# A change to a kernel

A Trainium2 kernel in raw Bass. Each change is traced through the code before it is run; then its result is given, and at the end why.

## The inputs

From the reference program:

~~~python
kernel_name = 'mk_vit_tower_d2_tok_img256_r4_c4d653'
~~~

The reference program's inputs, by name, type and shape:

~~~text
x: float32 [128, 1, 64, 64]
L0_tok_W: float32 [7, 64]
L0_tok_b: float32 [64]
L0_attn_Wk: float32 [64, 64]
L0_attn_bk: float32 [64]
L0_attn_Wq: float32 [64, 64]
L0_attn_bq: float32 [64]
L0_attn_Wv: float32 [64, 64]
L0_attn_bv: float32 [64]
L0_attn_Wr: float32 [64, 64]
L0_attn_br: float32 [64]
L0_ffn_gate_w: float32 [64, 16]
L0_ffn_gate_b: float32 [16]
L0_ffn_w1: float32 [16, 64, 128]
L0_ffn_w2: float32 [16, 64, 128]
L0_ffn_w3: float32 [16, 128, 64]
L1_attn_wqv_w: float32 [1536, 64]
L1_attn_wqv_b: float32 [1536]
L1_attn_wk: float32 [8, 64]
L1_attn_fanin_w: float32 [64, 64]
L1_attn_fanin_b: float32 [64]
L1_ffn_route_id: int32 [64]
L1_ffn_Wi: float32 [128, 64]
L1_ffn_bi: float32 [128]
L1_ffn_Wr: float32 [2, 16, 128, 128]
L1_ffn_br: float32 [2, 16, 128]
L1_ffn_Ws: float32 [2, 1, 128, 128]
L1_ffn_bs: float32 [2, 1, 128]
L1_ffn_Wo: float32 [64, 128]
L1_ffn_bo: float32 [64]
~~~

## The kernel

This version passes the check below. Parts that the changes do not touch are left out, as marked.

~~~python
from contextlib import ExitStack
import numpy as np
import concourse.bass as bass
from concourse import mybir
F32 = mybir.dt.float32
F16 = mybir.dt.float16
I32 = mybir.dt.int32
ALU = mybir.AluOpType
ACT = mybir.ActivationFunctionType
AX = mybir.AxisListType
P = 128
IMGS = 128
S = 64
D = 64
PAIRS = IMGS // 2
HEADS = 8
EXPERTS = 16
HID = 128
EPS = 1e-5
G4 = PAIRS // 4
# ... lines 21 to 25 left out
W_SCALE = 64.0
LO_SCALE = 2048.0
KA = 96
QK = HEADS * D
# ... lines 30 to 35 left out
def resize_rows(n, to=8):
    scale = n / to
# ... lines 38 to 77 left out
def build(nc, a, out, scratch):
    with ExitStack() as ctx:
# ... lines 80 to 84 left out
        xn = sb("xn", [P, PAIRS + 8, D])
        big = sb("big", [P, PAIRS * D])
        big2 = sb("big2", [P, 2 * EXPERTS * (HID + 1)])
        ident = sb("ident", [P, P])
        stat = sb("stat", [P, 6, PAIRS])
# ... lines 90 to 121 left out
        gst = sb("gst", [P, 7, 4])
        disp = sb("disp", [P, 2, 4, 8, EXPERTS])
        gT = sb("gT", [P, 2, 512])
        eye2 = sb("eye2", [P, D])
        yw = sb("yw", [P, 2, 512])
        hid = absd0[:, 0:2048].rearrange("p (a n) -> p a n", a=4)
        silu = absd0[:, 2048:3072].rearrange("p (a n) -> p a n", a=2)
        acc = absd0[:, 4096:5120].rearrange("p (a n) -> p a n", a=2)
        wqv = sb("wqv", [KA, 3 * QK])
        fan = sb("fan", [KA, D])
        wk_diag = sb("wk_diag", [KA, HEADS, D])
        pick = sb("pick", [P, 8, P], F16)
        neg_eye = sb("neg_eye", [P, P], F16)
# ... lines 135 to 137 left out
        xs1 = sb("xs1", [P, 2 * D])
        xT1 = sb("xT1", [KA, 2, P])
        xTq = sb("xTq", [KA, P])
        qk = sb("qk", [P, 2, 2, QK], F16)
# ... lines 142 to 150 left out
        attk = sb("attk", [P, HEADS, S])
        attq = sb("attq", [P, 4, P])
        vf = sb("vf", [P, 2, 2, 4, D])
# ... lines 154 to 157 left out
        wc = big2[:, 0:2 * EXPERTS * (HID + 1)].rearrange("p (l e n) -> p l e n", l=2, e=EXPERTS)
        ws = sb("ws", [HID, 2, HID + 1])
# ... lines 160 to 167 left out
        ps = [pp[:, i, :] for i in range(8)]
        x_in = [sem(f"x_in{k}") for k in range(4)]
        tok_in = sem("tok_in")
        attn_in = sem("attn_in")
# ... lines 172 to 180 left out
        ln_step = [sem(f"ln_step{k}") for k in range(4)]
        ln_sd = [sem(f"ln_sd{k}") for k in range(4)]
        xn_ready = [sem(f"xn_ready{k}") for k in range(4)]
        h_ready = [sem(f"h_ready{k}") for k in range(4)]
        x_all = big2[:, 0:PAIRS * D].rearrange("p (n j) -> p n j", j=64)
# ... lines 186 to 192 stand in the diff
            "out_ps", "out_sb")}
        moe_in = sem("moe_in")
        w12_in = sem("w12_in")
        w12_ready = sem("w12_ready")
        pads = sem("pads")
        C = {n: sem("c_" + n) for n in (
            "xs", "xT_ps", "xT_sb", "xh", "xl", "logit_ps", "logit_sb", "gate", "gap", "tanh", "disp",
            "gT_ps", "gT", "gb0", "gb1", "gb2", "gb3", "h1_ps", "h2_ps", "silu", "hid", "y_ps", "yw", "acc", "fin_ps", "sum", "eye2")}
        l1_in = sem("l1_in")
        X = {n: sem("d_" + n) for n in (
            "xs", "wk_in", "consts", "xT_ps", "xT_sb", "xTq", "q_ps", "k_ps", "qlo_ps", "klo_ps", "half", "tb0", "tb1",
            "diffD", "diffA", "red", "abs", "tree", "pooled", "e_ps", "esum", "et_ps", "etaken", "spread0", "spread1", "exp", "zr", "attk", "attq_ps", "attq",
            "o_ps", "tanh", "y", "yT_ps", "yT", "fan_ps", "hx", "sum", "vb_ps", "vb", "vf_ps", "vf")}
        mlp_in = sem("mlp_in")
        wc_ready = sem("wc_ready")
# ... lines 208 to 210 left out
        def layernorm_dve(dve, k):
            step = ln_step[k]
            total, mean, var, sd, r, t = (stat[:, n, :] for n in range(6))
            x = xn[:, 0:PAIRS, :]
            sq = big[:].rearrange("p (n d) -> p n d", d=D)
            dve.tensor_reduce(total, h[:], AX.X, ALU.add).then_inc(step, 1)
            dve.wait_ge(step, 1)
            dve.tensor_scalar(mean, total, 1.0 / D, None, ALU.mult).then_inc(step, 1)
            dve.wait_ge(step, 2)
            dve.tensor_tensor(x, h[:], mean.unsqueeze(2).to_broadcast([P, PAIRS, D]), ALU.subtract).then_inc(step, 1)
            dve.wait_ge(step, 3)
            dve.tensor_tensor(sq, x, x, ALU.mult).then_inc(step, 1)
            dve.wait_ge(step, 4)
            dve.tensor_reduce(total, sq, AX.X, ALU.add).then_inc(step, 1)
            dve.wait_ge(step, 5)
            dve.tensor_scalar(var, total, 1.0 / D, EPS, ALU.mult, ALU.add).then_inc(step, 1)
            dve.wait_ge(ln_sd[k], 1)
            dve.reciprocal(r, sd).then_inc(step, 1)
            dve.wait_ge(step, 7)
            dve.tensor_tensor(t, r, r, ALU.mult).then_inc(step, 1)
            dve.wait_ge(step, 8)
            dve.tensor_tensor(t, t, var, ALU.mult).then_inc(step, 1)
            dve.wait_ge(step, 9)
            dve.tensor_scalar(t, t, -0.5, 1.5, ALU.mult, ALU.add).then_inc(step, 1)
            dve.wait_ge(step, 10)
            dve.tensor_tensor(r, r, t, ALU.mult).then_inc(step, 1)
            dve.wait_ge(step, 11)
            dve.tensor_tensor(x, x, r.unsqueeze(2).to_broadcast([P, PAIRS, D]), ALU.mult).then_inc(xn_ready[k], 1)
# ... lines 239 to 244 stand in the diff
            at = slice(size * c, size * c + size)
            total, mean, var, sd, r, t = (stat[:, k, at] for k in range(6))
            x = xn[:, at, :]
            wide = [P, size, D]
            dve.wait_ge(X["sum"], size * c + size)
            dve.tensor_reduce(total, h[:, at, :], AX.X, ALU.add).then_inc(step, 1)
            dve.wait_ge(step, n + 1)
            dve.tensor_scalar(mean, total, 1.0 / D, None, ALU.mult).then_inc(step, 1)
            dve.wait_ge(step, n + 2)
            dve.tensor_tensor(x, h[:, at, :], mean.unsqueeze(2).to_broadcast(wide), ALU.subtract).then_inc(step, 1)
# ... lines 255 to 271 left out
            dve.tensor_tensor(r, r, t, ALU.mult).then_inc(step, 1)
            yield
            dve.wait_ge(step, n + 11)
            dve.tensor_tensor(x, x, r.unsqueeze(2).to_broadcast(wide), ALU.mult).then_inc(xn_ready[3], 1)
            yield
        def select_weights(eng, g, js, done):
            if g >= 3:
                eng.wait_ge(M["h2"], 4 * (g - 2))
            for j in js:
                r = eng.value_load(route[0:1, 4 * g + j:4 * g + j + 1], min_val=0, max_val=EXPERTS - 1)
                op = eng.tensor_copy(wsel[g % 3][:, :, j, :].unsqueeze(2), wc[:, :, bass.ds(r, 1), :])
            op.then_inc(M[done], 1)
# ... lines 284 to 290 stand in the diff
        w12_f = big2[:, 0:PAIRS * D].rearrange("p (w e n) -> p w e n", w=2, e=EXPERTS)
        @block.sync
        def _(sp):
            for k in range(4):
                sp.dma_start(x_all[:, 16 * k:16 * k + 16, :], a["x_rows"][:, 16 * k:16 * k + 16, :]).then_inc(x_in[k], 16)
            sp.dma_start(ident[:], a["c_ident"]).then_inc(attn_in, 16)
            sp.dma_start(same_head[:], a["c_head"]).then_inc(attn_in, 16)
            sp.wait_ge(zeroed, 1)
            for b in range(2):
                at = slice(64 * b, 64 * b + 64)
                sp.dma_start(wk_bd[at, at], a["wk0_t"]).then_inc(attn_in, 16)
                sp.dma_start(wqv_bd[at, 0, at], a["wq0_t"]).then_inc(attn_in, 16)
                sp.dma_start(wqv_bd[at, 1, at], a["wv0_t"]).then_inc(attn_in, 16)
                sp.dma_start(wr_bd[at, at], a["wr0_t"]).then_inc(attn_in, 16)
                sp.dma_start(bk2[at, :], a["L0_attn_bk"].unsqueeze(1)).then_inc(attn_in, 16)
# ... lines 306 to 311 stand in the diff
                sp.dma_start(rows[u], tok_rows[:, u, :]).then_inc(tok_out, 16)
            sp.wait_ge(tok_out, 16 * 8)
            sp.dma_start(h[:], scratch.rearrange("(n m) d -> m n d", m=P)).then_inc(h_in, 16)
            sp.wait_ge(rowed_ps, 4)
# ... lines 316 to 330 stand in the diff
            sp.dma_start(wi[0:D, :], a["wi_t"]).then_inc(mlp_in, 16)
            sp.dma_start(wi[D:D + 1, :], a["L1_ffn_bi"].unsqueeze(0)).then_inc(mlp_in, 16)
            sp.wait_ge(w12_ready, 2)
            sp.dma_start(wc, a["wrb_t"]).then_inc(mlp_in, 16)
# ... lines 335 to 340 stand in the diff
                    if not (first and k < 4):
                        sp.wait_ge(C["yw"], 8 * g + k - 3)
                    sp.dma_start(gB[0:64, k % 4, :],
# ... lines 344 to 355 stand in the diff
                for kind in range(2):
                    for part in range(2):
                        if b == 0:
                            sp.wait_ge(X["half"], 4 * p + 2 * kind + part + 1)
                        for half in range(2):
                            src = qk[64 * b + 32 * half:64 * b + 32 * half + 32, kind, part, :]
                            to = slice(64 * kind + 32 * part, 64 * kind + 32 * part + 32)
                            dst = blocks[to, b, :, half, :] if kind == 0 else blocks[to, b, half, :, :]
                            sp.dma_start(dst, src.unsqueeze(1).to_broadcast([32, 2, QK])).then_inc(X[f"tb{b}"], 16)
            def spread(p, odd, b, j, first):
                if j == 0:
                    sp.wait_ge(X["red"], ND * (2 * p + b) + 8)
                else:
                    sp.wait_ge(X["red"], ND * (2 * p + b + 1))
                    sp.wait_ge(X["pooled"], 2 * p + b + 1)
                    sp.wait_ge(X["etaken"], p + 1)
                if not first:
# ... lines 373 to 380 stand in the diff
                    for j in range(2):
                        for b in range(2):
# ... lines 383 to 392 stand in the diff
                    pair(2 * i + odd, odd, 4, bass.ds(2 * i + odd + 2, 1))
            for j in range(2):
                for b in range(2):
                    spread(PAIRS - 1, 1, b, j, False)
            sp.wait_ge(X["tb0"], FILL * (PAIRS + 1))
            sp.wait_ge(X["xs"], 16 * (PAIRS + 2))
            for g in range(G4):
# ... lines 400 to 402 left out
            sp.wait_ge(M["out"], 16 * G4)
        @block.tensor
        def _(pe):
# ... lines 406 to 512 left out
            def moe_weights(g, b):
                pe.wait_ge(C["disp"], 3 * g + 3)
                for j in range(4):
                    mm = pe.transpose(ps[7][:, P * j:P * j + P], disp[:, b, j, :, :].rearrange("p c e -> p (c e)"), ident[:])
                mm.then_inc(C["gT_ps"], 1)
            def moe_down(n, k, first):
                pe.wait_ge(C["hid"], 2 * n + 2)
                if not first:
                    pe.wait_ge(C["yw"], n - 1)
# ... lines 522 to 525 left out
            def moe_sum(g, b, turned):
                pe.wait_ge(C["acc"], 7 * (g + 1))
                pe.wait_ge(C["xT_sb"], turned)
                pe.wait_ge(C["xh"], turned)
                pe.wait_ge(C["xl"], turned)
# ... lines 531 to 537 stand in the diff
                    n = 8 * g + k
                    for e in range(2):
                        if not (first and k == 0):
                            pe.wait_ge(C["silu"], 2 * n + e - 1)
                        pe.matmul(ps[e], w12_hi[:, 0, 2 * k + e, :], x2[:, b, :], start=True, stop=False)
                        pe.matmul(ps[e], w12_lo[:, 0, 2 * k + e, :], x2[:, b, :], start=False, stop=True).then_inc(C["h1_ps"], 1)
                        if not (first and k == 0):
                            pe.wait_ge(C["hid"], 2 * n + e - 1)
                        pe.matmul(ps[2 + e], w12_hi[:, 1, 2 * k + e, :], x2[:, b, :], start=True, stop=False)
# ... lines 547 to 552 stand in the diff
                        moe_turn(g + 1)
                    if k == 2:
                        pe.wait_ge(C["gT"], g + 1)
                        moe_gate(g + 1)
                        if not first:
                            moe_sum(g - 1, 1 - b, g + 2)
                    if k == 7:
                        moe_weights(g + 1, 1 - b)
            moe_turn(0)
            moe_gate(0)
# ... lines 563 to 596 stand in the diff
                    pe.wait_ge(X["attq"], p - 1)
                pe.matmul(ps[6], xT1[:, odd, :], wqv[:, 2 * QK:3 * QK], start=True, stop=True).then_inc(X["vb_ps"], 1)
            def values_f(p, odd):
                pe.wait_ge(X["vb"], p + 1)
                for image in range(2):
                    for half in range(2):
                        w = wqv[:, QK:2 * QK].rearrange("k (n o d) -> k n o d", o=2, d=D)[:, :, half, :]
# ... lines 604 to 606 left out
            def turn_attn(p):
                pe.wait_ge(X["attk"], p + 1)
# ... lines 609 to 685 left out
            def pair(q, odd, at):
# ... lines 687 to 717 left out
                if at >= 1:
# ... lines 719 to 729 stand in the diff
                for odd in range(2):
                    pair(2 * i + odd, odd, 4)
            last = PAIRS - 1
# ... lines 733 to 736 left out
            pe.wait_ge(X["sum"], last - 1)
            sum_e(last, False, False)
            turn_e(last)
            pe.wait_ge(X["etaken"], PAIRS)
# ... lines 741 to 806 left out
        def _(act):
# ... lines 808 to 838 left out
            for g in range(G8):
# ... lines 840 to 842 left out
                for b in range(2):
                    half = slice(64 * b, 64 * b + 64)
# ... lines 845 to 860 left out
            def moe_x(g, b):
                act.wait_ge(C["xT_ps"], g + 1)
                act.wait_ge(C["logit_ps"], g)
                nc.scalar.copy(xT4[0:D, :], ps[6][0:D, :]).then_inc(C["xT_sb"], 1)
                nc.scalar.copy(x2[0:D, b, :], ps[6][0:D, :]).then_inc(C["xh"], 1)
            def moe_weights(g, b, at):
                act.wait_ge(C["gT_ps"], g + 1)
                if at >= 1:
                    act.wait_ge(C["yw"], 8 * (g - 1))
                nc.scalar.copy(gT[:, b, :], ps[7]).then_inc(C["gT"], 1)
            def spread_gates(g, b, k, first):
                if not (first and k < 4):
# ... lines 873 to 908 stand in the diff
                for image in range(2):
                    at = slice(64 * image, 64 * image + 64)
                    nc.scalar.copy(xTq[0:D, at].rearrange("d (i x t) -> d x i t", i=2, x=4),
                                   ps[7][0:D, at].rearrange("d (x i t) -> d x i t", x=4, i=2)).then_inc(X["xTq"], 1)
            def high_q(p, first):
                act.wait_ge(X["q_ps"], p + 1)
                if not first:
                    act.wait_ge(X["tb0"], FILL * p)
                    act.wait_ge(X["tb1"], FILL * p)
                nc.scalar.activation(qk[:, 0, 0, :], ps[6], ACT.Copy, scale=1.0 / LO_SCALE).then_inc(X["half"], 1)
            def high_k(p):
                act.wait_ge(X["k_ps"], p + 1)
                nc.scalar.activation(qk[:, 1, 0, :], ps[6], ACT.Copy, scale=1.0 / LO_SCALE).then_inc(X["half"], 1)
# ... lines 922 to 927 stand in the diff
                    act.wait_ge(X["o_ps"], p - 1)
                nc.scalar.copy(vb[:, odd].rearrange("p h d -> p (h d)"), ps[6]).then_inc(X["vb"], 1)
            def values_f(p, odd):
                act.wait_ge(X["vf_ps"], p + 1)
                nc.scalar.copy(vf[:, odd].rearrange("p i n d -> p (i n d)"), ps[6]).then_inc(X["vf"], 1)
# ... lines 933 to 977 left out
            def pair(q, odd, at):
# ... lines 979 to 1015 left out
                    exponentials(q - 1, 2, at == 1)
# ... lines 1017 to 1028 stand in the diff
                for odd in range(2):
                    pair(2 * i + odd, odd, 4)
            last = PAIRS - 1
# ... lines 1032 to 1036 left out
            def root(c):
                act.wait_ge(ln_step[3], 11 * c + 6)
# ... lines 1039 to 1076 left out
        def _(dve):
# ... lines 1078 to 1086 left out
            for t in (xT4[D:D + 1, :], xT1[D:D + 1], xTq[D:D + 1, :], yT[D:D + 1, :], xT5[D:D + 1]):
                dve.memset(t, 1.0).then_inc(pads, 1)
            for half in range(2):
                at = slice(64 * half, 64 * half + 64)
                for b in range(2):
                    dve.memset(pair_ones[at, b, 2 * b + half:2 * b + half + 1], 1.0)
# ... lines 1093 to 1096 left out
            for u in range(8):
                dve.wait_ge(tok_ps, u + 1)
# ... lines 1099 to 1104 stand in the diff
            dve.wait_ge(w12_ready, 1)
            dve.scalar_tensor_tensor(out=w12_lo[:].rearrange("p w e n -> p (w e n)"), in0=big2[:, 0:PAIRS * D], scalar=W_SCALE,
                                     in1=w12_hi[:].rearrange("p w e n -> p (w e n)"), op0=ALU.mult,
                                     op1=ALU.subtract).then_inc(w12_ready, 1)
            dve.wait_ge(attn_in, ATTN_IN)
            dve.tensor_tensor(eye2[:], ident[:, 0:D], ident[:, D:P], ALU.add).then_inc(C["eye2"], 1)
# ... lines 1111 to 1174 left out
            def gating(g, b):
                m1, m2, r1, r2 = (gst[:, n, :] for n in range(4))
                gap, th = gst[:, 4, :], gst[:, 5, :]
# ... lines 1178 to 1184 left out
                def wide(v):
# ... lines 1186 to 1199 left out
                dve.tensor_tensor(gap, m2, m1, ALU.subtract).then_inc(C["gap"], 1)
# ... lines 1201 to 1218 left out
            def weigh(g, b, k, at):
                dve.wait_ge(C["y_ps"], 8 * g + k + 1)
                dve.wait_ge(C[f"gb{k % 4}"], 32 * (2 * g + k // 4 + 1))
                if k == 0:
                    if at >= 2:
                        dve.wait_ge(C["fin_ps"], g - 1)
                    out = acc[:, b, :]
                else:
                    if not (at == 0 and k < 3):
                        dve.wait_ge(C["acc"], 7 * g + k - 2 if k > 2 else 7 * g)
                    out = yw[:, k % 2, :]
                dve.tensor_tensor(out, ps[4 + k % 2], gB[:, k % 4, :], ALU.mult).then_inc(C["yw"], 1)
            def add_up(g, at):
# ... lines 1232 to 1238 stand in the diff
                    for e in range(2):
                        dve.wait_ge(C["h2_ps"], 2 * n + e + 1)
                        dve.wait_ge(C["silu"], 2 * n + e + 1)
                        if not (at == 0 and k < 2):
                            dve.wait_ge(C["y_ps"], n - 1)
                        dve.scalar_tensor_tensor(out=hid[:, 2 * (k % 2) + e, :], in0=ps[2 + e], scalar=1.0 / W_SCALE,
                                                 in1=silu[:, e, :], op0=ALU.mult, op1=ALU.mult).then_inc(C["hid"], 1)
                        if gates is not None and k >= 3:
# ... lines 1247 to 1282 stand in the diff
                dve.reciprocal(zst[:, 1, :], zst[:, 0, :]).then_inc(X["zr"], 1)
            def gated(p):
                dve.wait_ge(X["tanh"], p + 1)
                dve.wait_ge(X["o_ps"], p + 1)
                dve.scalar_tensor_tensor(out=osb[:, 1, 0, :], in0=osb[:, 0, 0, :], scalar=1.0, in1=ps[7][:, P:P + D],
                                         op0=ALU.add, op1=ALU.mult).then_inc(X["y"], 1)
            def finish(p, slot):
                dve.wait_ge(X["fan_ps"], p + 1)
                dve.tensor_tensor(h[:, slot, :], ps[7][:, 192:256].unsqueeze(1), h[:, slot, :], ALU.add).then_inc(X["sum"], 1)
# ... lines 1292 to 1297 left out
            def pair(q, odd, slot, at):
                for b in range(2):
                    if at >= 2:
                        dve.wait_ge(X[f"spread{b}"], SPREAD * (q - 1))
                    for d in range(ND):
                        reduce(2 * q + b, odd, b, d)
                        if b == 0 and d == 3:
                            if at >= 3:
                                finish(q - 3, slot)
                            if at >= 2:
# ... lines 1308 to 1315 stand in the diff
                    pair(2 * i + odd, odd, bass.ds(2 * i + odd - 3, 1), 4)
            last = PAIRS - 1
            reciprocals(last - 1)
            finish(last - 2, slice(last - 2, last - 1))
            dve.wait_ge(X["pooled"], 2 * last + 1)
            dve.wait_ge(X["abs"], 2 * NA * (2 * last + 1) + 2 * NP)
            dve.tensor_reduce(score[:, 1, 1, 16 * ND:16 * ND + 16 * NP], absd[1], AX.X, ALU.add).then_inc(X["pooled"], 1)
            def add_output(g):
                dve.wait_ge(M["o_ps"], g + 1)
# ... lines 1325 to 1331 stand in the diff
            next(norm)
            select_weights(dve, 0, (3,), "seld")
            reciprocals(last)
            next(norm)
            finish(last - 1, slice(last - 1, last))
            next(norm)
            select_weights(dve, 1, (3,), "seld")
            gated(last)
            for i in range(G4 + 4):
# ... lines 1341 to 1344 left out
                if i < 4 * (PARTS - 1):
                    if i % 4 == 0:
                        norm = layernorm_part(dve, i // 4 + 1)
# ... lines 1348 to 1351 left out
        def _(pool):
            def linear_q(g, step, stat, op, done):
                pool.wait_ge(B[step], g + 1)
                qq = qv[g % 2][:, :, 0, :].rearrange("p u (n k) -> p u n k", k=8)
                nc.gpsimd.tensor_tensor(qq, qq, qst[:, g % 2, stat].unsqueeze(3).to_broadcast([P, 4, 16, 8]), op).then_inc(B[done], 1)
            for g in range(G8):
                linear_q(g, "qmax", 0, ALU.subtract, "qcen")
                linear_q(g, "qrec", 2, ALU.mult, "qnorm")
            def load_x(g, at, first):
# ... lines 1361 to 1392 stand in the diff
                for m, w in enumerate((32, 16, 8, 4, 2)):
                    if m:
                        pool.wait_ge(X["tree"], 5 * s + m)
                    nc.gpsimd.tensor_tensor(x[:, :, 0:w], x[:, :, 0:w], x[:, :, w:2 * w], ALU.add).then_inc(X["tree"], 1)
# ... lines 1397 to 1399 left out
                nc.gpsimd.tensor_tensor(score[:, odd, b, 16 * ND:16 * ND + 16 * NP].unsqueeze(2), x[:, :, 0:1], x[:, :, 1:2],
                                        ALU.add).then_inc(X["pooled"], 1)
# ... lines 1402 to 1415 left out
            with pool.Fori(2, PAIRS // 2) as i:
                for odd in range(2):
                    pair(2 * i + odd, odd, 4)
            last = PAIRS - 1
            normalise(last - 1, False)
            def output_bias(c):
# ... lines 1422 to 1428 stand in the diff
            for g in range(1, G4):
                select_weights(pool, g, (0, 1, 2), "selp")
# ... lines 1431 to 1454 left out
~~~

## The check

Each version is built for the chip and then run in the instruction-level simulator with its race detector on. The run must end, and the outputs must be finite and agree with the reference within bounds. A version can fail by a data race, a semaphore race, a deadlock, NaN or inf, wrong values, a read of memory that it has not written, or a refusal by the build. The simulator fills memory that was never written with NaN and refuses most reads of bytes that still belong to an earlier tile. The race detector takes semaphore waits and drains, with what follows from them, as order. Queue order serves between TensorE's matmuls and transposes, except in the row-tile case below; on another engine it does not order a compute instruction's write after an earlier compute instruction's read, whatever the distance. It also counts as data races, when nothing orders them, two engines on one PSUM bank and 32-partition quadrant, reads included; two matmuls from different row tiles of one tiling mode into one bank and quadrant; and two Pool instructions in which different Q7 cores both read or both write the same 16 partitions, the cores being counted from each operand's start partition. A wait on an engine's compute instruction covers its earlier compute instructions. Most reads of SBUF or PSUM bytes last written under another tensor's name are refused, padding included.

## Change 1, to the kernel above

~~~diff
--- before.py
+++ after.py
@@ -186,7 +186,7 @@
         tok_rows = big[:].rearrange("p (u n) -> p u n", u=8)
         absd = [t[:, 0:NP * 1024].rearrange("p (n w) -> p n w", w=D) for t in (absd0, absd1)]
         abse = [t[:, NP * 1024:NA * 1024].rearrange("p (m n) -> p m n", m=4) for t in (absd0, absd1)]
-        wk_b = big[0:D, 0:QK].rearrange("p (h d) -> p h d", d=D)
+        wk_b = attk[0:D]
         B = {n: sem("b_" + n) for n in (
             "k_ps", "k_sb", "kmax", "kcen", "kexp", "ksum", "krec", "qv_ps", "qv_sb", "qmax", "qcen",
             "qexp", "qsum", "qrec", "qnorm", "kT_ps", "kT_sb", "qT_ps", "qT_sb", "ctx_ps", "ctx_sb", "att_ps", "att_sb",
@@ -239,6 +239,64 @@
         def layernorm_act(act, k):
             act.wait_ge(ln_step[k], 6)
             nc.scalar.activation(stat[:, 3, :], stat[:, 2, :], ACT.Sqrt).then_inc(ln_sd[k], 1)
+        MID_AT = (slice(0, 48), slice(48, PAIRS))
+        MID, MID_VAR = 3 * 4 + 8, (3 * 4 + 2, 4 + 2)
+        def layernorm_mid(dve, c):
+            step, n, at = ln_step[2], MID * c, MID_AT[c]
+            squares2 = big[:].rearrange("p (n d) -> p n d", d=D)
+            chunks = [slice(k, k + 16) for k in range(at.start, at.stop, 16)]
+            m = len(chunks)
+            total, mean, var, sd, r, t = (stat[:, k, at] for k in range(6))
+            wide = [P, 16, D]
+            dve.wait_ge(C["sum"], at.stop // 4)
+            for x in chunks:
+                dve.tensor_reduce(stat[:, 0, x], h[:, x, :], AX.X, ALU.add).then_inc(step, 1)
+                if x.stop < at.stop:
+                    yield
+            n += m
+            dve.wait_ge(step, n)
+            dve.tensor_scalar(mean, total, 1.0 / D, None, ALU.mult).then_inc(step, 1)
+            n += 1
+            yield
+            dve.wait_ge(step, n)
+            for x in chunks:
+                dve.tensor_tensor(xn[:, x, :], h[:, x, :], stat[:, 1, x].unsqueeze(2).to_broadcast(wide), ALU.subtract).then_inc(step, 1)
+                yield
+            for k, x in enumerate(chunks):
+                dve.wait_ge(step, n + k + 1)
+                dve.tensor_tensor(squares2[:, x, :], xn[:, x, :], xn[:, x, :], ALU.mult).then_inc(step, 1)
+                yield
+            n += m
+            for k, x in enumerate(chunks):
+                dve.wait_ge(step, n + k + 1)
+                dve.tensor_reduce(stat[:, 0, x], squares2[:, x, :], AX.X, ALU.add).then_inc(step, 1)
+                if x.stop < at.stop:
+                    yield
+            n += 2 * m
+            dve.wait_ge(step, n)
+            dve.tensor_scalar(var, total, 1.0 / D, EPS, ALU.mult, ALU.add).then_inc(step, 1)
+            n += 1
+            assert n == MID * c + MID_VAR[c]
+            yield
+            dve.wait_ge(ln_sd[2], c + 1)
+            dve.reciprocal(r, sd).then_inc(step, 1)
+            dve.wait_ge(step, n + 1)
+            dve.tensor_tensor(t, r, r, ALU.mult).then_inc(step, 1)
+            dve.wait_ge(step, n + 2)
+            dve.tensor_tensor(t, t, var, ALU.mult).then_inc(step, 1)
+            dve.wait_ge(step, n + 3)
+            dve.tensor_scalar(t, t, -0.5, 1.5, ALU.mult, ALU.add).then_inc(step, 1)
+            dve.wait_ge(step, n + 4)
+            dve.tensor_tensor(r, r, t, ALU.mult).then_inc(step, 1)
+            dve.wait_ge(step, n + 5)
+            yield
+            for x in chunks:
+                op = dve.tensor_tensor(xn[:, x, :], xn[:, x, :], stat[:, 4, x].unsqueeze(2).to_broadcast(wide), ALU.mult)
+                if x.stop < at.stop:
+                    op.then_inc(step, 1)
+                else:
+                    op.then_inc(xn_ready[2], 1)
+                yield
         def layernorm_part(dve, c):
             step, n = ln_step[3], 11 * c
             size = PAIRS // PARTS
@@ -284,7 +342,8 @@
         ATTN_IN = 16 * 18
         MOE_IN = 16 * 5
         FILL, SPREAD = 16 * 8, 16 * 2
-        L1_IN = 16 * 6
+        L1_IN = 16 * 4
+        WC = 10
         GATE = 14
         MLP_IN = 16 * 6
         PADS = 19
@@ -306,6 +365,10 @@
                 sp.dma_start(br2[at, :], a["L0_attn_br"].unsqueeze(1)).then_inc(attn_in, 16)
                 sp.dma_start(bqv[:, 0, b, :], a["L0_attn_bq"].partition_broadcast(P)).then_inc(attn_in, 16)
                 sp.dma_start(bqv[:, 1, b, :], a["L0_attn_bv"].partition_broadcast(P)).then_inc(attn_in, 16)
+            sp.wait_ge(pads, PADS)
+            sp.dma_start(wk_b, a["L1_attn_wk"].partition_broadcast(D)).then_inc(X["wk_in"], 16)
+            sp.dma_start(wqv[0:D, :], a["wqv_t"]).then_inc(X["wk_in"], 16)
+            sp.dma_start(wqv[D:D + 1, :], a["L1_attn_wqv_b"].unsqueeze(0)).then_inc(X["wk_in"], 16)
             rows = scratch.rearrange("(u m c) d -> u m (c d)", u=8, m=P)
             for u in range(8):
                 sp.wait_ge(tok_sb, u + 1)
@@ -316,15 +379,12 @@
             for n, w in enumerate(("L0_ffn_w1", "L0_ffn_w2")):
                 for b in range(2):
                     sp.dma_start(w12_f[64 * b:64 * b + 64, n, :, :], a[w].rearrange("e d n -> d e n")).then_inc(w12_in, 16)
-            sp.wait_ge(pads, PADS)
             sp.dma_start(w3[:], a["L0_ffn_w3"].rearrange("e n o -> n e o")).then_inc(moe_in, 16)
             sp.dma_start(gate[0:D, :], a["L0_ffn_gate_w"]).then_inc(moe_in, 16)
             sp.dma_start(gate[D:D + 1, :], a["L0_ffn_gate_b"].unsqueeze(0)).then_inc(moe_in, 16)
             sp.dma_start(rank[:], a["c_rank"]).then_inc(moe_in, 16)
             sp.dma_start(row_of[:], a["c_row"]).then_inc(l1_in, 16)
             sp.dma_start(pick[:].rearrange("p a b -> p (a b)"), a["c_pick"]).then_inc(moe_in, 16)
-            sp.dma_start(wqv[0:D, :], a["wqv_t"]).then_inc(l1_in, 16)
-            sp.dma_start(wqv[D:D + 1, :], a["L1_attn_wqv_b"].unsqueeze(0)).then_inc(l1_in, 16)
             sp.dma_start(fan[0:D, :], a["fanin_t"]).then_inc(l1_in, 16)
             sp.dma_start(fan[D:D + 1, :], a["L1_attn_fanin_b"].unsqueeze(0)).then_inc(l1_in, 16)
             sp.dma_start(route[:], a["L1_ffn_route_id"].unsqueeze(0)).then_inc(l1_in, 16)
@@ -335,6 +395,8 @@
             sp.dma_start(ws[:], a["wsb_t"]).then_inc(mlp_in, 16)
             sp.dma_start(wo[:], a["wo_t"]).then_inc(mlp_in, 16)
             sp.dma_start(bo[:], a["L1_ffn_bo"].partition_broadcast(P)).then_inc(mlp_in, 16)
+            def load_pair(at):
+                sp.dma_start(xs1[:, 0:D].unsqueeze(1), xn[:, at, :]).then_inc(X["xs"], 16)
             def spread_gates(g, b, first):
                 sp.wait_ge(C["gT"], g + 1)
                 for k in range(8):
@@ -344,12 +406,13 @@
                                  gT[2 * k:P:EXPERTS, b, :].unsqueeze(1).to_broadcast([8, 8, 512])).then_inc(C[f"gb{k % 4}"], 16)
             for b in range(2):
                 spread_gates(b, b, b == 0)
-            with sp.Fori(1, G4 // 2) as i:
+            with sp.Fori(1, G4 // 2 - 1) as i:
                 for b in range(2):
                     spread_gates(2 * i + b, b, False)
-            sp.wait_ge(C["sum"], G4)
+            spread_gates(G4 - 2, 0, False)
             sp.wait_ge(xn_ready[2], 1)
-            sp.dma_start(wk_b, a["L1_attn_wk"].partition_broadcast(D)).then_inc(X["wk_in"], 16)
+            load_pair(slice(0, 1))
+            spread_gates(G4 - 1, 1, False)
             def fill_blocks(p, b, first):
                 if not first:
                     sp.wait_ge(X["diffA"], 2 * NA * (2 * (p - 1) + b + 1))
@@ -373,8 +436,6 @@
                     sp.wait_ge(X["exp"], p)
                 sp.dma_start(attn[64 * b + 32 * j:64 * b + 32 * j + 32, 0:S, :].rearrange("p s h -> p (s h)"),
                              score[:, odd, b, P * j:P * j + P]).then_inc(X[f"spread{b}"], 16)
-            def load_pair(at):
-                sp.dma_start(xs1[:, 0:D].unsqueeze(1), xn[:, at, :]).then_inc(X["xs"], 16)
             def pair(q, odd, at, following):
                 fill_blocks(q, 1, at == 0)
                 if at >= 1:
@@ -383,10 +444,12 @@
                             spread(q - 1, 1 - odd, b, j, at == 1)
                 fill_blocks(q + 1, 0, False)
                 load_pair(following)
-            load_pair(slice(0, 1))
+            sp.wait_ge(C["yw"], 8 * G4)
             fill_blocks(0, 0, True)
             load_pair(slice(1, 2))
             for q in range(4):
+                if q == 1:
+                    sp.wait_ge(xn_ready[2], 2)
                 pair(q, q % 2, q, slice(q + 2, q + 3))
             with sp.Fori(2, PAIRS // 2) as i:
                 for odd in range(2):
@@ -531,7 +594,27 @@
                 for j in range(4):
                     mm = pe.matmul(ps[6][:, D * j:D * j + D], acc[:, b, P * j:P * j + P], eye2[:], start=True, stop=True)
                 mm.then_inc(C["fin_ps"], 1)
-            def moe_group(g, b, first, second=False):
+            def turn(p, at):
+                if at >= 3:
+                    pe.wait_ge(X["sum"], p - 3)
+                if at == 2:
+                    pe.wait_ge(X["etaken"], p - 2)
+                pe.wait_ge(X["xs"], 16 * (p + 1))
+                pe.transpose(ps[7][:, 0:P], xs1[:], ident[:]).then_inc(X["xT_ps"], 1)
+            def queries(p, at):
+                pe.wait_ge(X["xTq"], 2 * p + 2)
+                if at >= 1:
+                    pe.wait_ge(X["vf"], p - 1)
+                elif p:
+                    pe.wait_ge(C["sum"], G4)
+                pe.matmul(ps[6], xTq[:], wqv[:, 0:QK], start=True, stop=True).then_inc(X["q_ps"], 1)
+            def keys(p, odd):
+                pe.wait_ge(X["half"], 4 * p + 2)
+                pe.matmul(ps[6], xT1[:, odd, :], wk_diag[:].rearrange("p h d -> p (h d)"), start=True, stop=True).then_inc(X["k_ps"], 1)
+            def low(p, odd, kind):
+                pe.wait_ge(X["half"], 4 * p + 2 * kind + 1)
+                pe.matmul(ps[6], neg_eye[:], qk[:, kind, 0, :], start=False, stop=True, skip_group_check=True).then_inc(X["klo_ps" if kind else "qlo_ps"], 1)
+            def moe_group(g, b, first, second=False, last=False):
                 pe.wait_ge(C["xh"], g + 1)
                 pe.wait_ge(C["xl"], g + 1)
                 for k in range(8):
@@ -547,6 +630,23 @@
                         pe.matmul(ps[2 + e], w12_lo[:, 1, 2 * k + e, :], x2[:, b, :], start=False, stop=True).then_inc(C["h2_ps"], 1)
                     if not (first and k == 0):
                         moe_down(n - 1, (k - 1) % 8, first and k < 3)
+                    if last:
+                        if k == 1:
+                            pe.wait_ge(C["gT"], G4)
+                            turn(0, 0)
+                        if k == 2:
+                            moe_sum(g - 1, 1 - b, g + 1)
+                        if k == 4:
+                            pe.wait_ge(X["consts"], 3)
+                            pe.wait_ge(C["sum"], G4 - 1)
+                            queries(0, 0)
+                        if k == 5:
+                            low(0, 0, 0)
+                        if k == 6:
+                            keys(0, 0)
+                        if k == 7:
+                            low(0, 0, 1)
+                        continue
                     if k == 0:
                         if not (first or second):
                             pe.wait_ge(C["sum"], g - 1)
@@ -563,34 +663,14 @@
             moe_weights(0, 0)
             moe_group(0, 0, True)
             moe_group(1, 1, False, True)
-            with pe.Fori(1, G4 // 2) as i:
+            with pe.Fori(1, G4 // 2 - 1) as i:
                 for b in range(2):
                     moe_group(2 * i + b, b, False)
+            moe_group(G4 - 2, 0, False)
+            moe_group(G4 - 1, 1, False, last=True)
             moe_down(8 * G4 - 1, 7, False)
-            moe_sum(G4 - 1, 1, G4 + 1)
-            pe.wait_ge(l1_in, L1_IN)
-            pe.wait_ge(C["sum"], G4)
-            pe.wait_ge(C["gT"], G4 + 1)
-            pe.wait_ge(xn_ready[2], 1)
-            pe.wait_ge(X["consts"], 3)
-            def turn(p, at):
-                if at >= 3:
-                    pe.wait_ge(X["sum"], p - 3)
-                if at == 2:
-                    pe.wait_ge(X["etaken"], p - 2)
-                pe.wait_ge(X["xs"], 16 * (p + 1))
-                pe.transpose(ps[7][:, 0:P], xs1[:], ident[:]).then_inc(X["xT_ps"], 1)
-            def queries(p, at):
-                pe.wait_ge(X["xTq"], 2 * p + 2)
-                if at >= 1:
-                    pe.wait_ge(X["vf"], p - 1)
-                pe.matmul(ps[6], xTq[:], wqv[:, 0:QK], start=True, stop=True).then_inc(X["q_ps"], 1)
-            def keys(p, odd):
-                pe.wait_ge(X["half"], 4 * p + 2)
-                pe.matmul(ps[6], xT1[:, odd, :], wk_diag[:].rearrange("p h d -> p (h d)"), start=True, stop=True).then_inc(X["k_ps"], 1)
-            def low(p, odd, kind):
-                pe.wait_ge(X["half"], 4 * p + 2 * kind + 1)
-                pe.matmul(ps[6], neg_eye[:], qk[:, kind, 0, :], start=False, stop=True, skip_group_check=True).then_inc(X["klo_ps" if kind else "qlo_ps"], 1)
+            pe.wait_ge(X["half"], 4)
+            moe_sum(G4 - 1, 1, G4)
             def values_b(p, odd, at):
                 pe.wait_ge(X["half"], 4 * (p + 2))
                 if at >= 3:
@@ -719,11 +799,6 @@
                     values_b(q - 1, 1 - odd, at)
                 for b in range(2):
                     image(q, b, at, extra)
-            turn(0, 0)
-            queries(0, 0)
-            low(0, 0, 0)
-            keys(0, 0)
-            low(0, 0, 1)
             for q in range(4):
                 pair(q, q % 2, q)
             with pe.Fori(2, PAIRS // 2) as i:
@@ -873,36 +948,6 @@
                     act.wait_ge(C["yw"], 8 * g + k - 3)
                 act.dma_start(gB[64:P, k % 4, :],
                               gT[2 * k + 1:P:EXPERTS, b, :].unsqueeze(1).to_broadcast([8, 8, 512])).then_inc(C[f"gb{k % 4}"], 16)
-            def moe_group(g, b, first):
-                act.wait_ge(C["gT"], g + 1)
-                for k in range(2):
-                    spread_gates(g, b, k, first)
-                for k in range(8):
-                    n = 8 * g + k
-                    for e in range(2):
-                        act.wait_ge(C["h1_ps"], 2 * n + e + 1)
-                        if not (first and k == 0):
-                            act.wait_ge(C["hid"], 2 * n + e - 1)
-                        nc.scalar.activation(silu[:, e, :], ps[e], ACT.Silu, scale=1.0 / W_SCALE).then_inc(C["silu"], 1)
-                    if k < 6:
-                        spread_gates(g, b, k + 2, first)
-                    if k == 0:
-                        moe_x(g + 1, 1 - b)
-                    if k == 5:
-                        act.wait_ge(C["gap"], g + 2)
-                        nc.scalar.activation(gst[:, 5, :], gst[:, 4, :], ACT.Tanh, scale=0.5).then_inc(C["tanh"], 1)
-                    if k == 7:
-                        moe_weights(g + 1, 1 - b, 0 if first else 1)
-            moe_x(0, 0)
-            act.wait_ge(C["gap"], 1)
-            nc.scalar.activation(gst[:, 5, :], gst[:, 4, :], ACT.Tanh, scale=0.5).then_inc(C["tanh"], 1)
-            moe_weights(0, 0, 0)
-            for b in range(2):
-                moe_group(b, b, b == 0)
-            with act.Fori(1, G4 // 2) as i:
-                for b in range(2):
-                    moe_group(2 * i + b, b, False)
-            layernorm_act(act, 2)
             def prepare_x(p, odd):
                 act.wait_ge(X["xT_ps"], p + 1)
                 nc.scalar.copy(xT1[0:D, odd, :], ps[7][0:D, 0:P]).then_inc(X["xT_sb"], 1)
@@ -922,6 +967,55 @@
             def low(p, kind):
                 act.wait_ge(X["klo_ps" if kind else "qlo_ps"], p + 1)
                 nc.scalar.copy(qk[:, kind, 1, :], ps[6]).then_inc(X["half"], 1)
+            def middle_root(c):
+                act.wait_ge(ln_step[2], (MID_VAR[0], MID + MID_VAR[1])[c])
+                at = MID_AT[c]
+                nc.scalar.activation(stat[:, 3, at], stat[:, 2, at], ACT.Sqrt).then_inc(ln_sd[2], 1)
+            def moe_group(g, b, first, root=False, last=False):
+                act.wait_ge(C["gT"], g + 1)
+                for k in range(2):
+                    spread_gates(g, b, k, first)
+                for k in range(8):
+                    n = 8 * g + k
+                    for e in range(2):
+                        act.wait_ge(C["h1_ps"], 2 * n + e + 1)
+                        if not (first and k == 0):
+                            act.wait_ge(C["hid"], 2 * n + e - 1)
+                        nc.scalar.activation(silu[:, e, :], ps[e], ACT.Silu, scale=1.0 / W_SCALE).then_inc(C["silu"], 1)
+                    if k < 6:
+                        spread_gates(g, b, k + 2, first)
+                    if root and k == 2:
+                        middle_root(0)
+                    if last:
+                        if k == 1:
+                            prepare_x(0, 0)
+                        if k == 4:
+                            high_q(0, True)
+                        if k == 5:
+                            low(0, 0)
+                        if k == 6:
+                            high_k(0)
+                        if k == 7:
+                            low(0, 1)
+                        continue
+                    if k == 0:
+                        moe_x(g + 1, 1 - b)
+                    if k == 5:
+                        act.wait_ge(C["gap"], g + 2)
+                        nc.scalar.activation(gst[:, 5, :], gst[:, 4, :], ACT.Tanh, scale=0.5).then_inc(C["tanh"], 1)
+                    if k == 7:
+                        moe_weights(g + 1, 1 - b, 0 if first else 1)
+            moe_x(0, 0)
+            act.wait_ge(C["gap"], 1)
+            nc.scalar.activation(gst[:, 5, :], gst[:, 4, :], ACT.Tanh, scale=0.5).then_inc(C["tanh"], 1)
+            moe_weights(0, 0, 0)
+            for b in range(2):
+                moe_group(b, b, b == 0)
+            with act.Fori(1, G4 // 2 - 1) as i:
+                for b in range(2):
+                    moe_group(2 * i + b, b, False)
+            moe_group(G4 - 2, 0, False, root=True)
+            moe_group(G4 - 1, 1, False, last=True)
             def values_b(p, odd, first):
                 act.wait_ge(X["vb_ps"], p + 1)
                 if not first:
@@ -1017,12 +1111,8 @@
                 absolute(s, 1, 5, q, first)
                 if at >= 1:
                     exponentials(q - 1, 3, at == 1)
-            act.wait_ge(pads, PADS)
-            prepare_x(0, 0)
-            high_q(0, True)
-            low(0, 0)
-            high_k(0)
-            low(0, 1)
+            middle_root(1)
+            act.wait_ge(C["fin_ps"], G4)
             for q in range(4):
                 pair(q, q % 2, q)
             with act.Fori(2, PAIRS // 2) as i:
@@ -1099,6 +1189,14 @@
                 dve.tensor_tensor(tok_rows[:, u, :].rearrange("p (c d) -> p c d", d=D),
                                   ps[4 + u % 2].rearrange("p (c d) -> p c d", d=D),
                                   tok_b[:].unsqueeze(1).to_broadcast([P, 8, D]), ALU.add).then_inc(tok_sb, 1)
+            dve.wait_ge(attn_in, ATTN_IN)
+            dve.wait_ge(X["wk_in"], 16 * 3)
+            dve.memset(wk_diag[D:KA], 0.0)
+            dve.tensor_scalar(neg_eye[:], ident[:], -LO_SCALE, None, ALU.mult).then_inc(X["consts"], 1)
+            dve.tensor_scalar(wqv[:, 0:QK], wqv[:, 0:QK], LO_SCALE, None, ALU.mult).then_inc(X["consts"], 1)
+            dve.scalar_tensor_tensor(out=wk_diag[0:D], in0=wk_b, scalar=LO_SCALE,
+                                     in1=ident[0:D, 0:D].unsqueeze(1).to_broadcast([D, HEADS, D]),
+                                     op0=ALU.mult, op1=ALU.mult).then_inc(X["consts"], 1)
             dve.wait_ge(h_in, 16)
             dve.wait_ge(tok_out, 16 * 8)
             layernorm_dve(dve, 0)
@@ -1232,7 +1330,7 @@
                 dve.wait_ge(C["fin_ps"], g + 1)
                 hg = h[:, at, :]
                 dve.tensor_tensor(hg, ps[6][:, 0:4 * D].rearrange("p (n d) -> p n d", d=D), hg, ALU.add).then_inc(C["sum"], 1)
-            def moe_group(g, b, last, at):
+            def moe_group(g, b, last, at, norm=None, pieces=(), final=False):
                 gates = None
                 for k in range(8):
                     n = 8 * g + k
@@ -1247,36 +1345,33 @@
                             next(gates, None)
                     if not (at == 0 and k == 0):
                         weigh(g if k else g - 1, b if k else 1 - b, (k - 1) % 8, at if k else at - 1)
-                    if k == 0:
+                    if k == 0 and not final:
                         low_x(g + 1, 1 - b)
-                    if k == 2:
+                    if k == 2 and not final:
                         gates = gating(g + 1, 1 - b)
                         next(gates)
                     if k == 3 and at >= 1:
                         add_up(g - 1, last)
-                    if k == 7:
+                    if k == 7 and not final:
                         for _ in gates:
                             pass
+                    if k in pieces:
+                        next(norm)
             low_x(0, 0)
             for _ in gating(0, 0):
                 pass
             for b in range(2):
                 moe_group(b, b, slice(4 * b - 4, 4 * b), b)
-            with dve.Fori(1, G4 // 2) as i:
+            with dve.Fori(1, G4 // 2 - 2) as i:
                 for b in range(2):
                     moe_group(2 * i + b, b, bass.ds(8 * i + 4 * b - 4, 4), 2)
+            norm = layernorm_mid(dve, 0)
+            for g, pieces in ((G4 - 4, (4, 5, 6, 7)), (G4 - 3, (0, 1, 2, 4, 5, 7)), (G4 - 2, (0, 1, 3, 4, 5, 6)), (G4 - 1, ())):
+                moe_group(g, g % 2, slice(4 * g - 4, 4 * g), 2, norm, pieces, g == G4 - 1)
             weigh(G4 - 1, 1, 7, 2)
             add_up(G4 - 1, slice(4 * G4 - 4, 4 * G4))
-            dve.wait_ge(C["sum"], G4)
-            layernorm_dve(dve, 2)
-            dve.memset(wk_diag[D:KA], 0.0)
-            dve.tensor_scalar(neg_eye[:], ident[:], -LO_SCALE, None, ALU.mult).then_inc(X["consts"], 1)
-            dve.wait_ge(l1_in, L1_IN)
-            dve.tensor_scalar(wqv[:, 0:QK], wqv[:, 0:QK], LO_SCALE, None, ALU.mult).then_inc(X["consts"], 1)
-            dve.wait_ge(X["wk_in"], 16)
-            dve.scalar_tensor_tensor(out=wk_diag[0:D], in0=wk_b, scalar=LO_SCALE,
-                                     in1=ident[0:D, 0:D].unsqueeze(1).to_broadcast([D, HEADS, D]),
-                                     op0=ALU.mult, op1=ALU.mult).then_inc(X["consts"], 1)
+            for _ in layernorm_mid(dve, 1):
+                pass
             def reciprocals(p):
                 dve.wait_ge(X["exp"], p + 1)
                 dve.wait_ge(X["attk"], p)
@@ -1308,8 +1403,9 @@
                                 reciprocals(q - 2)
                         if b == 1 and d == 7 and at >= 2:
                             gated(q - 2)
-            dve.wait_ge(X["hx"], 1)
             for q in range(4):
+                if q == 3:
+                    dve.wait_ge(X["hx"], 4)
                 pair(q, q % 2, slice(q - 3, q - 2), q)
             with dve.Fori(2, PAIRS // 2) as i:
                 for odd in range(2):
@@ -1325,7 +1421,7 @@
                 dve.wait_ge(M["hb"], g // PARTS + 1)
                 hg = h[:, 4 * g:4 * g + 4, :]
                 dve.tensor_tensor(hg, ps[4][:, 0:4 * D].rearrange("p (n d) -> p n d", d=D), hg, ALU.add).then_inc(M["fin"], 1)
-            dve.wait_ge(wc_ready, 4)
+            dve.wait_ge(wc_ready, WC)
             norm = layernorm_part(dve, 0)
             next(norm)
             gated(last - 1)
@@ -1361,32 +1457,46 @@
                 if not first:
                     pool.wait_ge(C["xT_ps"], g)
                 nc.gpsimd.tensor_copy(xs4[:].rearrange("p (n d) -> p n d", d=D), xn[:, at, :]).then_inc(C["xs"], 1)
-            def moe_group(g, b, following):
+            def add_shared(n):
+                if n == 0:
+                    pool.wait_ge(mlp_in, MLP_IN)
+                    for l in range(2):
+                        nc.gpsimd.tensor_tensor(ws[:, l, 0:HID], ws[:, l, 0:HID], ident[:], ALU.add).then_inc(wc_ready, 1)
+                    pool.wait_ge(wc_ready, 2)
+                l, e = n // 4, slice(4 * (n % 4), 4 * (n % 4) + 4)
+                nc.gpsimd.tensor_tensor(wc[:, l, e], wc[:, l, e], ws[:, l, :].unsqueeze(1).to_broadcast([P, 4, HID + 1]),
+                                        ALU.add).then_inc(wc_ready, 1)
+            def add_x(c):
+                x = slice(16 * c, 16 * c + 16)
+                nc.gpsimd.tensor_tensor(h[:, x, :], h[:, x, :], xn[:, x, :], ALU.add).then_inc(X["hx"], 1)
+            def moe_group(g, b, following, first=False, last=False):
                 for k in range(1, 8):
                     pool.wait_ge(C["yw"], 8 * g + k + 1)
                     if k > 1:
                         pool.wait_ge(C["acc"], 7 * g + k - 1)
                     nc.gpsimd.tensor_tensor(acc[:, b, :], acc[:, b, :], yw[:, k % 2, :], ALU.add).then_inc(C["acc"], 1)
-                    if k == 2:
+                    if k == 2 and following is not None:
                         load_x(g + 2, following, False)
+                    if first and k >= 4:
+                        add_shared(4 * b + k - 4)
+                    if last:
+                        if k == 2:
+                            pool.wait_ge(xn_ready[2], 1)
+                        if k in (2, 4, 6):
+                            add_x(k // 2 - 1)
             pool.wait_ge(xn_ready[1], 1)
             load_x(0, slice(0, 4), True)
             load_x(1, slice(4, 8), False)
             for b in range(2):
-                moe_group(b, b, slice(4 * b + 8, 4 * b + 12))
-            with pool.Fori(1, G4 // 2) as i:
+                moe_group(b, b, slice(4 * b + 8, 4 * b + 12), True)
+            with pool.Fori(1, G4 // 2 - 1) as i:
                 for b in range(2):
                     moe_group(2 * i + b, b, bass.ds(8 * i + 4 * b + 8, 4))
-            pool.wait_ge(mlp_in, MLP_IN)
+            moe_group(G4 - 2, 0, None)
+            moe_group(G4 - 1, 1, None, last=True)
             pool.wait_ge(l1_in, L1_IN)
-            for l in range(2):
-                nc.gpsimd.tensor_tensor(ws[:, l, 0:HID], ws[:, l, 0:HID], ident[:], ALU.add).then_inc(wc_ready, 1)
-            pool.wait_ge(wc_ready, 2)
-            for l in range(2):
-                nc.gpsimd.tensor_tensor(wc[:, l], wc[:, l], ws[:, l, :].unsqueeze(1).to_broadcast([P, EXPERTS, HID + 1]),
-                                        ALU.add).then_inc(wc_ready, 1)
-            pool.wait_ge(xn_ready[2], 1)
-            nc.gpsimd.tensor_tensor(h[:], h[:], xn[:, 0:PAIRS, :], ALU.add).then_inc(X["hx"], 1)
+            pool.wait_ge(xn_ready[2], 2)
+            add_x(3)
             def batch(s, p, odd, b, at):
                 x = absd[b]
                 pool.wait_ge(X["abs"], 2 * NA * s + 2 * NP)
@@ -1422,7 +1532,7 @@
                 pool.wait_ge(ln_step[3], 11 * c + 3)
                 hc = h[:, PAIRS // PARTS * c:PAIRS // PARTS * (c + 1), :]
                 nc.gpsimd.tensor_tensor(hc, hc, bo[:].unsqueeze(1).to_broadcast([P, PAIRS // PARTS, D]), ALU.add).then_inc(M["hb"], 1)
-            pool.wait_ge(wc_ready, 4)
+            pool.wait_ge(wc_ready, WC)
             select_weights(pool, 0, (0, 1, 2), "selp")
             output_bias(0)
             normalise(last, False)
~~~

### Trace

1. The diff, in order.
 - `wk_b` moves from `big` to `attk[0:D]`.
 - `layernorm_mid` is new: `ln_step[2]`, `ln_sd[2]`, `xn_ready[2]`, `stat`, `xn`, `big`, constants `MID`, `MID_VAR`.
 - `L1_IN` drops to 16*4 and `WC` is 10.
 - SP: the `wk_b` and `wqv` loads move early on `X["wk_in"]`, `load_pair(0)` moves between the last two gate spreads, and new waits stand on `C["yw"]` and on `xn_ready[2]` at 2.
 - PE: `turn`, `queries`, `keys`, `low` for pair 0 run inside the last MoE group (ps[6], ps[7]), and a block of waits goes.
 - ACT: the matching copies and `middle_root`.
 - DVE: `consts` computed early, the norm in pieces, `hx` waited at 4.
 - Pool: `add_shared`, `add_x` in chunks.

2. `wk_b`, shape [64, 8, 64], equals `attk[0:D]` with S = 64. The writer is the SP DMA on `wk_in`. The DVE waits `X["wk_in"]` at 16*3, which is exactly three DMAs (`wk_b` and two `wqv`). The first attention write of `attk` is far behind `X["consts"]` 3, which PE waits before `queries(0, 0)`. This is closed.

3. Constants. `l1_in` now counts `row_of`, `fan` twice and `route`: four, so 64. `moe_in` still has w3, gate twice, rank and pick: five. `wc_ready`: two `ws` adds plus eight `wc` adds (n = 0..7 from groups 0 and 1, k = 4..7) gives 10. These agree. `ATTN_IN` is 2 + 2*8 = 18 DMAs, all issued before the SP waits `pads`; some `pads` increments are in left-out lines, so nothing is claimed about them.

4. Does the generator for c = 0 finish in its pieces? `chunks` is three. Yields: two in the first reduces, one after mean, three subtracts, three squares, two in the second reduces, one after var, one after the Newton step, three multiplies: 16. Pieces are 4 + 6 + 6 = 16. The 16th `next`, in group 14 at k = 6, issues the last multiply with `xn_ready[2]`. Its first wait, `C["sum"]` at 48//4 = 12, is met by `add_up(11)` at k = 3 of group 12, one trip before the piece at k = 4. No hang there.

5. Can ACT and DVE block each other in group 14? Var is the 12th piece, at k = 1. `middle_root(0)` stands at ACT's k = 2, and the reciprocal is the 13th piece, at k = 3. The order is consistent.

6. Can PE hang in group 15? At k = 1, `turn(0, 0)` needs `X["xs"]` 16, from `load_pair` after `xn_ready[2]` 1, which depends only on group 14. SP has already issued spread_gates(14) by then, whose last `yw` need is 8*14+4 = 116, reached within group 14. At k = 4, `queries` needs `C["sum"]` 15, from `add_up(14)` at DVE's k = 3 of group 15, itself after PE's `moe_sum(14)` at k = 2. `low` and `keys` alternate with ACT's copies at k = 4, 5, 6, 7, one `half` each. This closes.

7. Does PE lose the `l1_in` order before `fan` is used? The fan-in matmul for pair 0 lies behind attention scores that need Pool's `pooled`, and Pool waits `l1_in` before `add_x(3)` and its first `batch`. The order follows transitively.

8. Do the counts of `ln_step[2]` agree with `MID = 3 * 4 + 8`, which is 20? By hand for c = 0, m = 3:
 - reduces: 3, waited at n = 3;
 - mean: 4, waited at 4;
 - subtracts: 5, 6, 7, waited at 5, 6, 7;
 - squares: 8, 9, 10, waited at 8, 9, 10;
 - reduces: 11, 12, 13, with n = 7 + 6 = 13, waited at 13;
 - var: 14, and the assert gives 0 + 14;
 - reciprocal 15, three `t` steps 16, 17, 18, `r` 19, waited at n + 5 = 19;
 - multiplies: `if x.stop < at.stop: op.then_inc(step, 1)` holds for stops 16 and 32, so 20 and 21; the third goes to `xn_ready[2]`.
 The part ends at 21, not 20.

9. Effect for c = 1, where n starts at 20 and m = 1. The reduce of `stat[:, 0, 48:64]` raises `step` from 21 to 22. Then n = 21 and `dve.wait_ge(step, n)` asks for 21, a value the c = 0 multiply already gave. The mean instruction, `dve.tensor_scalar(mean, total, ...)`, reads `total` with nothing waiting on the reduce that writes it. There is no yield and no other instruction between, since the single chunk has `x.stop == at.stop`. The Trainium skill, on VectorE's performance modes, states that the pipeline drain does not make a same-engine read after write safe and that a reduce's result was read stale without a semaphore.

10. Could the assert catch it? `n == MID * c + MID_VAR[c]` uses the same `MID`: 20 + 1 + 1 + 1 + 2 + 1 = 26 on both sides. It passes, so the build goes on.

11. The shift spreads. True values in c = 1 are reduce 22, mean 23, subtract 24, square 25, reduce 26, var 27. The subtract waits 22 though mean makes 23; the square waits 23 though the subtract makes 24. `middle_root(1)` waits `MID + MID_VAR[1]` = 20 + 6 = 26, which the second reduce gives, so ACT may read var at `stat[:, 2, 48:64]` before the DVE instruction that makes 27. That is an unordered pair across engines as well.

12. Is this a semaphore race instead? Only DVE raises `ln_step[2]`, in one queue, and each value comes from one known instruction; nothing clears it. The waits are merely too low, so the fault lies in the memory accesses. A hang does not follow either, since low waits are met early.

13. Weighing: the deadlock suspicions and constants close. The off-by-one base in the second part of the split norm leaves a chain of dependent DVE instructions and the ACT root unordered on every schedule. Whatever numbers come out, the race detector should report these pairs first. The forecast is a data race.

Verdict before the run: it fails with a data race (chance of passing: 4 in 100).

### Result

The version failed with a data race.

~~~text
RaceCondition: Single-core race (core 0)
READ(stat) without proper synchronization with prior op WRITE(stat) which is DVE instruction #936, but this READ is only synchronized with DVE instructions through #935.
Prior Instruction I-7647 : DVE TensorReduce wait:S[c_sum]>=16 out=[dt.float32@stat_set+48:[[384, 128], [1, 16]]] in=[dt.float32@h_set+3072:[[4096, 128], [64, 16], [1, 64]]] op=AluOpType.add axis=AxisListType.X  update:S[ln_step2]++1
Current Instruction I-7649 : DVE TensorScalarPtr wait:S[ln_step2]>=21 out=[dt.float32@stat_set+112:[[384, 128], [1, 16]]] in=[dt.float32@stat_set+48:[[384, 128], [1, 16]], 0.015625] op0=AluOpType.mult reverse0=False op1=AluOpType.bypass reverse1=False apply_transpose=False is_tensor_scalar_addr=False is_scalar_tensor_tensor=False is_tensor_tensor_scan=False negate_second_output=False  update:S[ln_step2]++1
~~~

## Trying a fix

Steps 8 and 9 found this fault. I-7649 is the mean of part c = 1; its `ln_step2` >= 21 is already met by the last counted c = 0 multiply. The reduce I-7647, DVE #936, gives 22. `MID` must count 21 increments, not 20.

~~~diff
--- before.py
+++ after.py
@@ -241,5 +241,5 @@
             nc.scalar.activation(stat[:, 3, :], stat[:, 2, :], ACT.Sqrt).then_inc(ln_sd[k], 1)
         MID_AT = (slice(0, 48), slice(48, PAIRS))
-        MID, MID_VAR = 3 * 4 + 8, (3 * 4 + 2, 4 + 2)
+        MID, MID_VAR = 3 * 4 + 9, (3 * 4 + 2, 4 + 2)
         def layernorm_mid(dve, c):
             step, n, at = ln_step[2], MID * c, MID_AT[c]
~~~

With base 21 the mean of part 1 waits 22, the subtract 23, the square 24, the second reduce 25, var 26, and `middle_root(1)` waits 27, each raised by its producer; the reciprocal chain ends at 32. The assert holds with 27 on both sides, and part 0 is unchanged. No wait exceeds what is raised, so no new hang. The remaining risk is a second race in the moved loads, `add_x` or the early pair 0, hidden by this one. Chance of passing: 80 in 100.

The patched version passed the check.

The run confirms that base 21 closes the reported pair and that no second fault shows in the check; the patched version was not run on a chip. It cures the fault: each wait of part 1 and `middle_root(1)` now counts its own producer. Only waits set one too low rise, so no overlap that was safe is lost and the change stays whole. The printed lines show no other base to mend.

## Why change 1 failed

The rule is in the Trainium skill's VectorE page: the DRAIN does not make a same-engine read after write safe, with stale reads measured on trn2, so in the check each dependent step needs a wait that covers its producer, or an explicit drain. Before the change, `layernorm_dve(dve, 2)` ran as one part with waits counted from zero and no carried base. A chip would likely be harmed (not run).

The trace in hindsight. The forecast was right, and steps 8 and 9 decided it. Step 10 rightly shows that the assert passes. Step 11's further pairs, the ACT root among them, follow from the code but the message does not name them; the patched version raises each of those waits by one and passes. Step 2's claim about the first `attk` write and step 7's about the use of `fan` rest partly on left-out lines; the passing run keeps both arrangements and reports nothing.

To carry over. When a chain of semaphore steps is split into chunks and a second part starts from a constant base, count every increment of the first part, leaving out those sent to another semaphore, and compare with that base. An assert that uses the same constant on both sides proves nothing about it.
